# A change to a kernel

A Trainium2 kernel in Tile for eight cores. Each change is traced through the code before it is run; then its result is given, and at the end why.

## The inputs

From the reference program:

~~~python
kernel_name = 'mk_seq_preln_d1_jaxref_r2_aa6592'
_drawn_inputs = setup_float32
def setup_float32(seed: int=0):
    np.random.seed(seed)
    _w = jnp.asarray
    def _L0_attn_setup():
        import jax, jax.numpy as jnp
        import numpy as np
        BATCH, SEQ, D_MODEL = (4, 1024, 512)
        D_STATE, D_CONV = (16, 4)
        def _silu(u):
            return u * jax.nn.sigmoid(u)
        key = jax.random.key(0)
        ks = jax.random.split(key, 6)
        s = 0.02
        x = jax.random.normal(ks[0], (BATCH, SEQ, D_MODEL), jnp.float32)
        in_proj_w = jax.random.normal(ks[1], (2 * D_MODEL, D_MODEL), jnp.float32) * s
        conv_w = jax.random.normal(ks[2], (D_MODEL, D_CONV), jnp.float32) * s
        conv_b = jax.random.normal(ks[3], (D_MODEL,), jnp.float32) * s
        x_proj_w = jax.random.normal(ks[4], (2 * D_STATE + 1, D_MODEL), jnp.float32) * s
        A_log = jnp.log(jnp.broadcast_to(jnp.arange(1, D_STATE + 1, dtype=jnp.float32), (D_MODEL, D_STATE)))
        D_param = jnp.ones((D_MODEL,), jnp.float32)
        out_proj_w = jax.random.normal(ks[5], (D_MODEL, D_MODEL), jnp.float32) * s
        return {'x': x, 'in_proj_w': in_proj_w, 'conv_w': conv_w, 'conv_b': conv_b, 'x_proj_w': x_proj_w, 'A_log': A_log, 'D_param': D_param, 'out_proj_w': out_proj_w}
    _L0_attn_in = _L0_attn_setup()
    def _L0_ffn_setup():
        import jax, jax.numpy as jnp
        import numpy as np
        TOP_K = 2
        EPS = 1e-10
        key = jax.random.key(0)
        k1, k2, k3, k4 = jax.random.split(key, 4)
        B, S, H, E = (4, 1024, 512, 8)
        tokens = jax.random.normal(k1, (B, S, H), dtype=jnp.float32)
        router_w = jax.random.normal(k2, (E, H), dtype=jnp.float32) * (1.0 / np.sqrt(H))
        router_b = jax.random.normal(k3, (E,), dtype=jnp.float32) * 0.01
        expert_weights = jax.random.normal(k4, (E, H, H), dtype=jnp.float32) * (1.0 / np.sqrt(H))
        return {'tokens': tokens, 'router_w': router_w, 'router_b': router_b, 'expert_weights': expert_weights}
    _L0_ffn_in = _L0_ffn_setup()
    _d = {'L0_attn_x': _L0_attn_in['x'], 'L0_attn_in_proj_w': _L0_attn_in['in_proj_w'], 'L0_attn_conv_w': _L0_attn_in['conv_w'], 'L0_attn_conv_b': _L0_attn_in['conv_b'], 'L0_attn_x_proj_w': _L0_attn_in['x_proj_w'], 'L0_attn_A_log': _L0_attn_in['A_log'], 'L0_attn_D_param': _L0_attn_in['D_param'], 'L0_attn_out_proj_w': _L0_attn_in['out_proj_w'], 'L0_ffn_router_w': _L0_ffn_in['router_w'], 'L0_ffn_router_b': _L0_ffn_in['router_b'], 'L0_ffn_expert_weights': _L0_ffn_in['expert_weights']}
    _x0 = _d['L0_attn_x']
    _d['L0_attn_x'] = jax.random.normal(jax.random.fold_in(jax.random.key(0), 1), (8, 1024, 512), dtype=_x0.dtype)
    del _x0
    return _d
def setup_float32(seed=0):
    import zlib
    import numpy as np
    out = dict(_drawn_inputs(seed))
    spreads = {'L0_attn_D_param': (1.0, 0.6)}
    factors = {'L0_attn_in_proj_w': 2.886,
     'L0_attn_conv_w': 3.533,
     'L0_attn_conv_b': 3.38,
     'L0_attn_x_proj_w': 8.0,
     'L0_attn_A_log': 8.0,
     'L0_attn_out_proj_w': 2.727}
    for name, (base, spread) in spreads.items():
        noise = np.random.default_rng([zlib.crc32(name.encode()), seed]).standard_normal(out[name].shape)
        drawn = base * np.exp(spread * noise) if base else spread * noise
        out[name] = jnp.asarray(drawn.astype(out[name].dtype))
    for name, factor in factors.items():
        out[name] = (out[name] * factor).astype(out[name].dtype)
    return out
def setup_inputs():
    return {k: jnp.asarray(v).astype(jnp.bfloat16) for k, v in setup_float32(0).items()}
~~~

## The kernel

This version passes the check below.

~~~python
from contextlib import ExitStack
from concourse import mybir, bass
import concourse.tile as tile
from concourse.libnrt import PhysicalAddress, logical_to_physical_core_id, get_dma_mask_from_physical
BF = mybir.dt.bfloat16
F32 = mybir.dt.float32
U32 = mybir.dt.uint32
ALU = mybir.AluOpType
AF = mybir.ActivationFunctionType
ET = mybir.EngineType
L, D, NS, NE, DT = 1024, 512, 16, 8, 4
CHUNKS = [384, 384, 256]
PIECES = [3, 3, 1, 1]
LA, LAG, NDBD, NH, STAG, HST, REST = 12, 8, 28, 5, 12, 18, 10
LM = max(CHUNKS)
LN_EPS = 1e-5
EPS = 1e-10
def input_shard_spec():
    return {"L0_attn_x": (("core_a", "core_b", "hbm"), None, None)}
def route(arm, r_src, r_dst):
    base = arm.logical - arm.logical % 8
    s = logical_to_physical_core_id(base + r_src, arm.node_id_4)
    d = logical_to_physical_core_id(base + r_dst, arm.node_id_4)
    pa = PhysicalAddress.from_phys(d, node_id=arm.node_id_4)
    return pa, get_dma_mask_from_physical(s, d)
class Streams:
    def __init__(self):
        self.items = []
    def add(self, gen, delay=1):
        self.items.append([gen, delay])
    def tick(self):
        for it in list(self.items):
            it[1] -= 1
            if it[1] <= 0:
                try:
                    it[1] = next(it[0]) or 1
                except StopIteration:
                    self.items.remove(it)
    def drain(self, n=2000):
        while self.items:
            self.tick()
            n -= 1
            assert n, "streams stuck"
class Banks:
    def __init__(self, pool):
        self.pool, self.tags, self.count, self.owner, self.turn = pool, ["mm"], {}, {}, 0
    def free(self):
        return any(self.count.get(t, 0) < 2 for t in self.tags)
    def take(self, shape, dtype=F32):
        self.turn += 1
        order = self.tags[self.turn % len(self.tags):] + self.tags[:self.turn % len(self.tags)]
        tag = min(order, key=lambda t: self.count.get(t, 0))
        self.count[tag] = self.count.get(tag, 0) + 1
        assert self.count[tag] <= 2
        tl = self.pool.tile(shape, dtype, name=tag, tag=tag, bufs=2)
        self.owner[id(tl)] = (tag, tl)
        return tl
    def drop(self, tl):
        tag, _ = self.owner.pop(id(tl))
        self.count[tag] -= 1
    @property
    def live(self):
        return sum(self.count.values())
def kernel(tc, ins, outs):
    nc = tc.nc
    V, A, P, T, S = nc.vector, nc.scalar, nc.gpsimd, nc.tensor, nc.sync
    x_in = ins["L0_attn_x"]
    out = outs[0]
    NCH = len(CHUNKS)
    NL = L // 128
    starts = [sum(CHUNKS[:i]) for i in range(NCH)]
    with (
        tc.sbuf_pool(name="const", bufs=1) as cp,
        tc.sbuf_pool(name="work", bufs=1) as wp,
        tc.psum_pool(name="psum", bufs=1) as pp,
        tc.tile_pool(name="dram", bufs=1, space=bass.MemoryType.DRAM) as dp,
    ):
        def w_tile(shape, dtype, name, bufs):
            return wp.tile(shape, dtype, name=name, tag=name, bufs=bufs)
        resp = [cp.tile([128, n, D], BF, name=f"x{i}") for i, n in enumerate(PIECES)]
        xt = res = [resp[i][:, j] for i, n in enumerate(PIECES) for j in range(n)]
        win = cp.tile([128, DT, 2 * D], BF, name="win")
        cw = cp.tile([128, DT, 4], BF, name="cw")
        cb = cp.tile([128, DT], BF, name="cb")
        alog = cp.tile([128, DT, NS], BF, name="alog")
        dpar = cp.tile([128, DT], BF, name="dpar")
        wxr = cp.tile([33, D], BF, name="wxr")
        wo = cp.tile([128, DT, D], BF, name="wo")
        rwr = cp.tile([NE, D], BF, name="rwr")
        rb = cp.tile([1, NE], BF, name="rb")
        wexp = cp.tile([128, NE, DT, D], BF, name="wexp")
        ident = cp.tile([128, 128], BF, name="ident")
        identf = cp.tile([128, 128], F32, name="identf")
        zero = cp.tile([128, 128], BF, name="zero")
        ones = cp.tile([128, 128], BF, name="ones")
        epst = cp.tile([128, 1], F32, name="epst")
        iota = cp.tile([128, 2, NE], F32, name="iota")
        carry = cp.tile([128, DT, NS], BF, name="carry")
        cbf = cp.tile([128, DT], F32, name="cbf")
        nega = cp.tile([128, DT, NS], F32, name="nega")
        cdiag = cp.tile([128, DT, 4, 128], BF, name="cdiag")
        ddiag = cp.tile([128, DT, 128], BF, name="ddiag")
        wx = cp.tile([128, DT, 33], BF, name="wx")
        rw = cp.tile([128, DT, NE], BF, name="rw")
        mhi = cp.tile([128, DT, NE], BF, name="mhi")
        mlo = cp.tile([128, DT, NE], BF, name="mlo")
        srep = cp.tile([128, NE], F32, name="srep")
        rbrep = cp.tile([128, NE], F32, name="rbrep")
        xrh = cp.tile([128, NL, NE], BF, name="xrh")
        xrl = cp.tile([128, NL, NE], BF, name="xrl")
        xs = cp.tile([128, DT, 4 + LM], BF, name="xs")
        banks = Banks(pp)
        bg = Streams()
        st = [dict() for _ in CHUNKS]
        live = {}
        daq = []
        wd = [NS * n for n in CHUNKS]
        zd = [None] + [dp.tile([128, wd[c] + 1], BF, name=f"zd{c}") for c in range(1, NCH)]
        x2live, kpos, moeq = [0], [0], [0]
        def load_x(t):
            S.dma_start(out=xt[t], in_=x_in[0, t * 128:(t + 1) * 128, :])
        def early_loads():
            for t in range(CHUNKS[0] // 128):
                load_x(t)
            S.dma_start_transpose(win[:, :, 0:D], ins["L0_attn_in_proj_w"][0:D, :])
            S.dma_start(out=wxr[:], in_=ins["L0_attn_x_proj_w"][:, :])
            S.dma_start(out=cw[:], in_=ins["L0_attn_conv_w"].rearrange("(t p) k -> p t k", p=128))
            with nc.allow_non_contiguous_dma(reason="small per-channel vectors"):
                S.dma_start(out=cb[:], in_=ins["L0_attn_conv_b"].rearrange("(t p) -> p t", p=128))
                S.dma_start(out=dpar[:], in_=ins["L0_attn_D_param"].rearrange("(t p) -> p t", p=128))
            S.dma_start(out=alog[:], in_=ins["L0_attn_A_log"].rearrange("(t p) n -> p t n", p=128))
            S.dma_start_transpose(win[:, :, D:2 * D], ins["L0_attn_in_proj_w"][D:2 * D, :])
            for t in range(CHUNKS[0] // 128, NL):
                load_x(t)
        lt = {}
        def late_loads():
            yield 10
            for c in range(1, NCH):
                with nc.allow_non_contiguous_dma(reason="one element a row"):
                    S.dma_start(out=zd[c][:, wd[c]:wd[c] + 1], in_=zero[:, 0:1])
                for q in range(4):
                    w = wd[c] // 4
                    S.dma_start(out=zd[c][:, q * w:(q + 1) * w].rearrange("p (j w) -> p j w", w=128),
                                in_=zero[:].unsqueeze(1).to_broadcast([128, w // 128, 128]))
                    yield 1
            S.dma_start(out=rwr[:], in_=ins["L0_ffn_router_w"][:, :])
            S.dma_start(out=rb[:], in_=ins["L0_ffn_router_b"].rearrange("(o e) -> o e", o=1))
            lt["won"] = w_tile([128, DT, D], BF, "xe", 3)
            S.dma_start(out=lt["won"][:], in_=ins["L0_attn_out_proj_w"].rearrange("(t p) d -> p t d", p=128))
            yield 2
            for h in range(2):
                lt["xT", h] = w_tile([128, DT, L // 2], BF, "xe", 3)
                S.dma_start_transpose(lt["xT", h][:], x_in[0, h * (L // 2):(h + 1) * (L // 2), :])
                yield 2
            S.dma_start_transpose(wo[:], ins["L0_attn_out_proj_w"][:, :])
            yield 2
            bg.add(setup_router(), 4)
            for e in range(NE):
                S.dma_start(out=wexp[:, e], in_=ins["L0_ffn_expert_weights"][e].rearrange("(t p) d -> p t d", p=128))
                yield 2
        def early_consts():
            A.preload_act_table_set("natural_log_exp_and_others")
            P.memset(ident[:], 0.0)
            P.affine_select(out=ident[:], in_=ident[:], compare_op=ALU.not_equal, fill=1.0, base=0,
                            pattern=[[-1, 128]], channel_multiplier=1)
            P.memset(epst[:], LN_EPS)
            P.memset(ones[:], 1.0)
            P.memset(zero[:], 0.0)
            P.memset(xs[:, :, 0:4], 0.0)
            for e in range(NE):
                P.memset(iota[:, :, e:e + 1], float(e))
            P.tensor_copy(identf[:], ident[:])
        def diag_consts():
            for dt in range(DT):
                P.affine_select(out=cdiag[:, dt], in_=cw[:, dt].unsqueeze(2).to_broadcast([128, 4, 128]),
                                compare_op=ALU.is_equal, fill=0.0, base=0, pattern=[[0, 4], [-1, 128]], channel_multiplier=1)
            P.affine_select(out=ddiag[:], in_=dpar[:].unsqueeze(2).to_broadcast([128, DT, 128]),
                            compare_op=ALU.is_equal, fill=0.0, base=0, pattern=[[0, DT], [-1, 128]], channel_multiplier=1)
        spare = []
        def spin(n):
            for _ in range(0 if kpos[0] == NK - 1 and moeq[0] < NL - CHUNKS[-1] // 128 else n):
                T.matmul(spare[-1], ident[:], ident[:], start=True, stop=True)
        def lag(n):
            yield n + min(4, (len(daq) + 1) // 2)
        def need_bank():
            while not banks.free():
                yield 1
        def setup_router():
            yield from need_bank()
            ps = banks.take([128, DT, NE], BF)
            for dt in range(DT):
                T.transpose(ps[:, dt], rwr[:, dt * 128:(dt + 1) * 128], ident[0:NE, 0:NE])
            yield 1
            A.copy(rw[:], ps[:])
            banks.drop(ps)
            yield 2
            yield from need_bank()
            ps = banks.take([128, DT + 2, NE])
            for dt in range(DT):
                for ot in range(DT):
                    T.matmul(ps[:, dt], lt["won"][:, ot, dt * 128:(dt + 1) * 128], rw[:, ot], start=ot == 0, stop=ot == DT - 1)
            for dt in range(DT):
                T.matmul(ps[:, DT], ones[:], rw[:, dt], start=dt == 0, stop=dt == DT - 1)
            T.matmul(ps[:, DT + 1], ones[0:1, :], rb[:], start=True, stop=True)
            yield 2
            A.copy(mhi[:], ps[:, 0:DT])
            A.copy(srep[:], ps[:, DT])
            A.copy(rbrep[:], ps[:, DT + 1])
            yield 4
            V.tensor_tensor(mlo[:], ps[:, 0:DT], mhi[:], ALU.subtract)
            banks.drop(ps)
            yield 1
            yield from need_bank()
            ps = banks.take([128, NL, NE])
            for t in range(NL):
                h, o = divmod(t, NL // 2)
                for dt in range(DT):
                    T.matmul(ps[:, t], lt["xT", h][:, dt, o * 128:(o + 1) * 128], rw[:, dt], start=dt == 0, stop=dt == DT - 1)
                if t % 2:
                    yield 1
            yield 1
            A.copy(xrh[:], ps[:])
            yield 12
            V.tensor_tensor(xrl[:], ps[:], xrh[:], ALU.subtract)
            banks.drop(ps)
        def head(c):
            first = c == 0
            Lc, l0 = CHUNKS[c], starts[c]
            NT = Lc // 128
            s = st[c]
            mv = w_tile([128, NT, 2], F32, "mv", 2)
            r = w_tile([128, NT], F32, "rstd", 2)
            for t in range(NT):
                bs = w_tile([128, 6], F32, "bs", 4)
                V.bn_stats(bs[:], xt[l0 // 128 + t])
                V.bn_aggr(mv[:, t], bs[:])
                yield 1
            yield 1
            while live.get("hold"):
                yield 1
            A.activation(r[:], mv[:, :, 1], AF.Ln, bias=epst[:])
            A.activation(r[:], r[:], AF.Exp, scale=-0.5)
            if first:
                A.preload_act_table_set("silu_and_others")
            yield from lag(1)
            xnT = w_tile([128, DT, Lc], BF, "xnT", 2)
            tps, xns = {}, {}
            for t in range(NT + 2):
                if t < NT:
                    xns[t] = w_tile([128, D], BF, "xn", 3)
                    V.tensor_scalar(xns[t][:], xt[l0 // 128 + t], mv[:, t, 0:1], r[:, t:t + 1], ALU.subtract, ALU.mult)
                if not first:
                    if t < NT:
                        S.dma_start_transpose(xnT[:, :, t * 128:(t + 1) * 128], xns[t][:])
                    else:
                        yield 1
                    yield 1
                    continue
                if 1 <= t <= NT:
                    yield from need_bank()
                    if first:
                        spin(9)
                    tps[t - 1] = banks.take([128, DT, 128], BF)
                    for dt in range(DT):
                        T.transpose(tps[t - 1][:, dt], xns[t - 1][:, dt * 128:(dt + 1) * 128], ident[:])
                if t >= 2:
                    (V.tensor_copy if first and t % 2 else A.copy)(xnT[:, :, (t - 2) * 128:(t - 1) * 128], tps[t - 2][:])
                    banks.drop(tps[t - 2])
                yield 1
            if first:
                V.tensor_copy(cbf[:], cb[:])
                ps = banks.take([128, DT, 64], BF)
                for dt in range(DT):
                    T.transpose(ps[:, dt, 0:33], wxr[:, dt * 128:(dt + 1) * 128], ident[0:33, 0:33])
                V.tensor_copy(wx[:], ps[:, :, 0:33])
                banks.drop(ps)
            else:
                Lp = CHUNKS[c - 1]
            while live.get("convdone", -1) < c - 1:
                yield 1
            if not first:
                V.tensor_copy(xs[:, :, 0:4], xs[:, :, Lp:Lp + 4])
            pend = None
            def evac():
                et, ps = pend
                (V.tensor_copy if first and et % 2 else A.copy)(xs[:, et, 4:4 + Lc], ps[:])
                banks.drop(ps)
            def proj(off):
                yield from need_bank()
                ps = banks.take([128, Lc])
                for dt in range(DT):
                    T.matmul(ps[:], win[:, dt, off:off + 128], xnT[:, dt], start=dt == 0, stop=dt == DT - 1)
                    if dt == 1 and not first:
                        yield 1
                return ps
            for et in range(DT):
                ps = yield from proj(et * 128)
                if pend:
                    evac()
                pend = (et, ps)
                yield 1
            evac()
            yield 1
            xc = s["xc"] = w_tile([128, DT, Lc], BF, "xc", 3)
            zs = s["zs"] = w_tile([128, DT, Lc], BF, "zs", 3)
            def conv(et):
                yield from need_bank()
                ps = banks.take([128, Lc])
                for k in range(4):
                    T.matmul(ps[:], cdiag[:, et, k], xs[:, et, 1 + k:1 + k + Lc], start=k == 0, stop=k == 3)
                A.activation(xc[:, et], ps[:], AF.Silu, bias=cbf[:, et:et + 1])
                banks.drop(ps)
            def zproj(et):
                yield from need_bank()
                ps = banks.take([128, Lc])
                for dt in range(DT):
                    T.matmul(ps[:], win[:, dt, D + et * 128:D + (et + 1) * 128], xnT[:, dt], start=dt == 0, stop=dt == DT - 1)
                if first:
                    V.tensor_copy(zs[:, et], ps[:])
                else:
                    A.activation(zs[:, et], ps[:], AF.Silu)
                banks.drop(ps)
            def silus(fs):
                while live.get("hold") or len(daq) > 1 or kpos[0] < live.get("rest", 0):
                    yield 1
                live["hold"] = True
                A.preload_act_table_set("silu_and_others")
                if c == 1:
                    z0 = st[0]["zs"]
                    A.activation(z0[:], z0[:], AF.Silu)
                    live["z0"] = True
                for f in fs:
                    if f is zproj:
                        live["convdone"] = c
                    for et in range(DT):
                        yield from f(et)
                        yield 1 + et % 2
                A.preload_act_table_set("natural_log_exp_and_others")
                live["hold"] = False
                live["rest"] = kpos[0] + REST
            if first:
                for et in range(DT):
                    yield from conv(et)
                A.preload_act_table_set("natural_log_exp_and_others")
                for et in range(DT):
                    yield from zproj(et)
                live["convdone"] = 0
            else:
                yield from silus([conv, zproj])
            if not first:
                xcT = s["xcT"] = w_tile([128, NT, D], BF, "xcT", 3)
                for dt in range(DT):
                    S.dma_start_transpose(xcT[:, :, dt * 128:(dt + 1) * 128], xc[:, dt])
            yield 1
            yield from need_bank()
            pr = banks.take([128, NT, 33])
            for t in range(NT):
                for dt in range(DT):
                    T.matmul(pr[:, t], xc[:, dt, t * 128:(t + 1) * 128], wx[:, dt], start=dt == 0, stop=dt == DT - 1)
            yield 1
            sq, sa = w_tile([128, NT, 1], F32, "sq", 2), w_tile([128, NT, 1], F32, "sa", 2)
            A.activation(sa[:], pr[:, :, 32:33], AF.Abs)
            A.activation(sa[:], sa[:], AF.Exp, scale=-1.0)
            A.activation(sa[:], sa[:], AF.Ln, bias=1.0)
            yield from lag(1)
            yield from need_bank()
            pc = banks.take([NS, Lc])
            for dt in range(DT):
                T.matmul(pc[:], wx[:, dt, NS:2 * NS], xc[:, dt], start=dt == 0, stop=dt == DT - 1)
            yield 1
            V.scalar_tensor_tensor(sq[:], pr[:, :, 32:33], 0.0, sa[:], ALU.max, ALU.add)
            dB = s["dB"] = w_tile([128, NS, NT], BF, "dB", 3)
            V.tensor_tensor(dB[:].rearrange("p n t -> p t n"), pr[:, :, 0:NS], sq[:].to_broadcast([128, NT, NS]), ALU.mult)
            banks.drop(pr)
            ct = w_tile([NS, Lc], BF, "ct", 1)
            A.copy(ct[:], pc[:])
            banks.drop(pc)
            cd = dp.tile([NS, Lc], BF, name=f"cd{c}")
            S.dma_start(out=cd[:], in_=ct[:])
            s["cd"], s["crep"] = cd, []
            bg.add(dbd_stream(c))
            bg.add(crep_stream(c))
            if first:
                bg.tick()
            yield 1
            yield from need_bank()
            dr = banks.take([128, Lc])
            for t in range(NT):
                T.matmul(dr[:, t * 128:(t + 1) * 128], sq[:, t].to_broadcast([128, 128]), identf[:], start=True, stop=True)
            if first:
                xcT = s["xcT"] = w_tile([128, NT, D], BF, "xcT", 3)
            s["yg"] = w_tile([128, DT, Lc], BF, "yg", 2)
            def xtr(t):
                ps = banks.take([128, DT, 128], BF)
                for dt in range(DT):
                    T.transpose(ps[:, dt], xc[:, dt, t * 128:(t + 1) * 128], ident[:])
                return ps
            def xcp(t, ps):
                (V.tensor_copy if first else A.copy)(xcT[:, t], ps[:].rearrange("p a b -> p (a b)"))
                banks.drop(ps)
            if first:
                A.activation(nega[:], alog[:], AF.Exp)
                V.tensor_scalar(nega[:], nega[:], -1.0, None, ALU.mult)
            yield 1
            o = 0 if first else 1
            dl = s["dl"] = w_tile([128, o + Lc], F32, "dl", 3)
            if o:
                A.mul(dl[:, 0:1], epst[:], 0.0)
            A.copy(dl[:, o:o + Lc], dr[:])
            banks.drop(dr)
            yield 1
            if first:
                for t in range(NT):
                    yield from need_bank()
                    ps = xtr(t)
                    yield 1
                    xcp(t, ps)
            s["ready"] = True
        def crep_stream(c):
            s = st[c]
            for n in range(0, NS, 2):
                while c and live.get("crepfree", 0) <= c * 8 + n // 2 - 9:
                    yield 1
                cr = w_tile([128, 2, CHUNKS[c]], BF, "crep", 9)
                for j in range(2):
                    S.dma_start(out=cr[:, j], in_=s["cd"][n + j:n + j + 1, :].to_broadcast([128, CHUNKS[c]]))
                s["crep"].append(cr)
                if c:
                    yield 1
            if c == 0:
                bg.add(late_loads())
        def dbd_stream(c):
            s = st[c]
            s["dbd"] = {}
            NT = CHUNKS[c] // 128
            if c:
                with nc.allow_non_contiguous_dma(reason="diagonal elements"):
                    S.dma_start(out=zd[c][:, 0:wd[c]].rearrange("p (j w) -> p j w", w=128)[:, :, 0],
                                in_=s["dB"][:].rearrange("p n t -> p (n t)"))
                view = zd[c][:].flatten()[0:128 * wd[c]].rearrange("(p w) -> p w", w=wd[c])
            for n in range(NS):
                while c * NS + n - NDBD >= live.get("dbdfree", 0):
                    yield 1
                db = w_tile([128, NT, 128], BF, "dbd", NDBD)
                if c:
                    S.dma_start(out=db[:].rearrange("p t w -> p (t w)"), in_=view[:, n * NT * 128:(n + 1) * NT * 128])
                else:
                    P.affine_select(out=db[:], in_=s["dB"][:, n, :].unsqueeze(2).to_broadcast([128, NT, 128]),
                                    compare_op=ALU.is_equal, fill=0.0, base=0,
                                    pattern=[[0, NT], [-1, 128]], channel_multiplier=1)
                s["dbd"][n] = db
                if n >= 5 or c:
                    left = 64 * c - kpos[0] - 6
                    yield max(1, min(4, left // (NS - n))) if c else 1
        KEYS = [(c, dt, n) for c in range(NCH) for dt in range(DT) for n in range(NS)]
        NK = len(KEYS)
        def bgen(k):
            if k >= NK:
                return
            c, dt, n = KEYS[k]
            s, Lc = st[c], CHUNKS[c]
            while n not in s["dbd"]:
                bg.tick()
            b = live["b", k] = pp.tile([128, 512], F32, name="b", tag="b", bufs=2)
            o = 1 if c else 0
            if c:
                T.matmul(b[:, 0:1], ident[:], carry[:, dt, n:n + 1], start=True, stop=True)
            for t in range(Lc // 128):
                T.matmul(b[:, o + t * 128:o + (t + 1) * 128], s["xcT"][:, t, dt * 128:(dt + 1) * 128], s["dbd"][n][:, t], start=True, stop=True)
            if c == 0 and not banks.live:
                spare[0] = b[:, 384:512]
                spin(1)
            if dt == DT - 1:
                live["dbdfree"] = c * NS + n + 1
        def da_flush():
            for _ in range(2):
                if daq and not live.get("hold"):
                    da(daq.pop(0))
        def da(k):
            if k >= NK:
                return
            c, dt, n = KEYS[k]
            W = CHUNKS[c] + (c > 0)
            dA = live["dA", k] = w_tile([128, W], F32, "dA", LA + 2)
            A.activation(dA[:], st[c]["dl"][:, 0:W], AF.Exp, scale=nega[:, dt, n:n + 1])
        def scan(k):
            c, dt, n = KEYS[k]
            Lc = CHUNKS[c]
            if n % 2 == 0:
                live["h", k // 2] = live["hs", k // 2] = w_tile([128, 2, Lc + (c > 0)], BF, "h", NH)
            h = live["h", k // 2]
            W = Lc + (c > 0)
            V.tensor_tensor_scan(h[:, n % 2], live.pop(("dA", k))[:], live.pop(("b", k))[:, 0:W], 0.0, ALU.mult, ALU.add)
        def save(k):
            c, dt, n = KEYS[k]
            if n % 2 and c < NCH - 1:
                A.copy(carry[:, dt, n - 1:n + 1], live["hs", k // 2][:, :, CHUNKS[c] - (c == 0)])
            live.pop(("hs", k // 2), None)
        def hmul(k):
            c, dt, n = KEYS[k]
            hc = live["hc", k // 2] = w_tile([128, 2, CHUNKS[c]], BF, "hc", NH)
            E = V if k == NK - 1 else P
            E.tensor_tensor(hc[:], live.pop(("h", k // 2))[:, :, (c > 0):], st[c]["crep"][n // 2][:], ALU.mult)
            if dt == DT - 1:
                live["crepfree"] = c * 8 + n // 2 + 1
        def ysum(k):
            if not 0 <= k < NK:
                return
            c, dt, n = KEYS[k]
            if n == 0:
                live["y", c, dt] = pp.tile([128, CHUNKS[c]], F32, name="y", tag="y", bufs=2)
                T.matmul(live["y", c, dt][:], ddiag[:, dt], st[c]["xc"][:, dt], start=True, stop=False)
            y = live["y", c, dt]
            T.matmul(y[:], ident[:], live["hc", k // 2][:, n % 2], start=False, stop=n == NS - 1)
            if n == NS - 1:
                live["gate"] = (c, dt)
        def gate():
            if "gate" in live:
                while not live.get("z0"):
                    bg.tick()
                    da_flush()
                c, dt = live.pop("gate")
                V.tensor_tensor(st[c]["yg"][:, dt], live.pop(("y", c, dt))[:], st[c]["zs"][:, dt], ALU.mult)
                if dt == DT - 1:
                    bg.add(post(c), 2)
        def chain(c, t, tail):
            s = st[c]
            gt = starts[c] // 128 + t
            ts = slice(t * 128, (t + 1) * 128)
            sm = lambda n, name, d=F32: w_tile([128, n], d, name, 3)
            while x2live[0] >= 2 and not tail:
                yield 1
            x2live[0] += 1
            xtag = "y" if tail else "x2"
            x2 = pp.tile([128, D], F32, name=xtag, tag=xtag, bufs=2)
            T.matmul(x2[:], ident[:], xt[gt], start=True, stop=False)
            for dt in range(DT):
                T.matmul(x2[:], s["yg"][:, dt, ts], wo[:, dt], start=False, stop=dt == DT - 1)
            yield 1
            yield from need_bank()
            lg = banks.take([128, NE])
            T.matmul(lg[:], ident[:], xrh[:, gt], start=True, stop=False)
            T.matmul(lg[:], ident[:], xrl[:, gt], start=False, stop=False)
            for dt in range(DT):
                T.matmul(lg[:], s["yg"][:, dt, ts], mhi[:, dt], start=False, stop=False)
                T.matmul(lg[:], s["yg"][:, dt, ts], mlo[:, dt], start=False, stop=dt == DT - 1)
            if tail:
                spin(16)
            yield 2
            bs, mv = w_tile([128, 6], F32, "bs2", 3), sm(2, "mv2")
            V.bn_stats(bs[:], x2[:])
            V.bn_aggr(mv[:], bs[:])
            yield 1
            while live.get("hold"):
                yield 1
            r, nmr, lt1, lgs = sm(1, "r2"), sm(1, "nmr"), sm(NE, "lt1"), sm(NE, "lgs")
            A.activation(r[:], mv[:, 1:2], AF.Ln, bias=epst[:])
            V.scalar_tensor_tensor(lt1[:], srep[:], mv[:, 0:1], lg[:], ALU.mult, ALU.subtract, reverse1=True)
            banks.drop(lg)
            A.activation(r[:], r[:], AF.Exp, scale=-0.5)
            yield from lag(1)
            V.scalar_tensor_tensor(nmr[:], mv[:, 0:1], -1.0, r[:], ALU.mult, ALU.mult)
            V.scalar_tensor_tensor(lgs[:], lt1[:], r[:], rbrep[:], ALU.mult, ALU.add)
            yield 1
            xn = w_tile([128, D], BF, "xn2", 2)
            A.activation(xn[:], x2[:], AF.Identity, bias=nmr[:], scale=r[:])
            m8, ix, negm = sm(8, "m8"), sm(8, "ix", U32), sm(1, "negm")
            V.max(m8[:], lgs[:])
            if tail:
                spin(12)
            yield from lag(1)
            A.mul(negm[:], m8[:, 0:1], -1.0)
            V.max_index(ix[:], m8[:], lgs[:])
            yield from need_bank()
            tp = banks.take([128, DT, 128], BF)
            for ht in range(DT):
                T.transpose(tp[:, ht], xn[:, ht * 128:(ht + 1) * 128], ident[:])
            while live.get("hold"):
                yield 1
            ex, sz, e2 = sm(NE, "ex"), sm(2, "sz"), sm(2, "e2")
            A.activation(ex[:], lgs[:], AF.Exp, bias=negm[:], accum_out=sz[:, 1:2])
            A.activation(e2[:], m8[:, 0:2], AF.Exp, bias=negm[:], accum_out=sz[:, 0:1])
            yield from lag(1)
            mk = w_tile([128, 2, NE], F32, "mk", 3)
            yield 1
            V.tensor_tensor(mk[:], iota[:], ix[:, 0:2].unsqueeze(2).to_broadcast([128, 2, NE]), ALU.is_equal)
            xnT = w_tile([128, DT, 128], BF, "xn2T", 2)
            A.copy(xnT[:], tp[:])
            banks.drop(tp)
            yield 1
            s_, Z = sz[:, 0:1], sz[:, 1:2]
            dm, g, cc, cf = sm(2, "dm"), sm(1, "g"), sm(2, "cc2"), sm(NE, "cf", BF)
            V.scalar_tensor_tensor(dm[:, 0:1], Z, EPS, s_, ALU.mult, ALU.add)
            V.scalar_tensor_tensor(dm[:, 1:2], dm[:, 0:1], EPS, s_, ALU.mult, ALU.max)
            yield 1
            V.reciprocal(dm[:], dm[:])
            if tail:
                spin(12)
            V.tensor_scalar(g[:], dm[:, 0:1], s_, EPS, ALU.mult, ALU.mult)
            V.tensor_scalar(cc[:], e2[:], dm[:, 1:2], None, ALU.mult)
            yield 1
            V.scalar_tensor_tensor(cc[:], cc[:], g[:], cc[:], ALU.mult, ALU.add)
            V.tensor_tensor(mk[:], mk[:], cc[:].unsqueeze(2).to_broadcast([128, 2, NE]), ALU.mult)
            yield 1
            V.tensor_tensor(cf[:], mk[:, 0], mk[:, 1], ALU.add)
            yield 1
            cr = w_tile([128, NE, 128], BF, "cr", 2)
            def crmm(hf):
                ps = banks.take([128, 4, 128])
                for j in range(4):
                    e = hf * 4 + j
                    T.matmul(ps[:, j], cf[:, e:e + 1].to_broadcast([128, 128]), ident[:], start=True, stop=True)
                return ps
            xes = []
            bg.add(moe(c, t, x2, xes, tail), 1)
            for hf in range(2):
                yield from need_bank()
                ps = crmm(hf)
                yield 1
                A.copy(cr[:, hf * 4:(hf + 1) * 4], ps[:])
                banks.drop(ps)
                yield from lag(1)
                while live.get("xe", 0) >= 3:
                    yield 1
                live["xe"] = live.get("xe", 0) + 1
                xe = w_tile([128, 4, DT, 128], BF, "xe", 3)
                V.tensor_tensor(xe[:], xnT[:].unsqueeze(1).to_broadcast([128, 4, DT, 128]),
                                cr[:, hf * 4:(hf + 1) * 4].unsqueeze(2).to_broadcast([128, 4, DT, 128]), ALU.mult)
                xes.append(xe)
        def moe(c, t, x2, xes, tail):
            gt = starts[c] // 128 + t
            step = 4 if tail else 2
            while moeq[0] != gt:
                yield 1
            for i0 in range(0, NE * DT, step):
                while i0 // (4 * DT) >= len(xes):
                    yield 1
                for i in range(i0, i0 + step):
                    e, ht = divmod(i, DT)
                    T.matmul(x2[:], xes[e // 4][:, e % 4, ht], wexp[:, e, ht], start=False,
                             stop=i == NE * DT - 1, skip_group_check=True)
                if (i0 + step) % (4 * DT) == 0:
                    live["xe"] -= 1
                yield 1
            moeq[0] += 1
            yield 1
            A.copy(res[gt], x2[:])
            x2live[0] -= 1
            i = next(i for i in range(len(PIECES)) if pstart[i] + PIECES[i] > gt)
            if gt == pstart[i] + PIECES[i] - 1:
                gather(i)
        def post(c):
            tail = c == NCH - 1
            banks.tags = ["mm"]
            while banks.count.get("x2", 0):
                yield 1
            if tail:
                spare.append(pp.tile([128, 128], F32, name="b", tag="b", bufs=2)[:])
            if tail:
                old, bg.items = bg.items, []
            for t in range(CHUNKS[c] // 128):
                bg.add(chain(c, t, tail), 1 + t * (1 if tail else STAG))
            if tail:
                bg.items = bg.items + old
            yield 1
        pstart = [sum(PIECES[:i]) for i in range(len(PIECES))]
        recv = [dp.tile([7, 128, n, D], BF, name=f"recv{i}") for i, n in enumerate(PIECES)]
        link = []
        def gather(i):
            cc = link[0]
            rows = slice(pstart[i] * 128, (pstart[i] + PIECES[i]) * 128)
            for arm in tc.SwitchCoreId([ET.Pool, ET.SP], n=128):
                rank = arm.logical % 8
                if rank:
                    pa, mask = route(arm, rank, 0)
                    cc.remote_dma(recv[i][rank - 1], resp[i][:], remote_sem=cc.sems[i],
                                  pid=pa.pnc, routing_id=pa.rid, dma_engine_mask=mask)
                else:
                    if i == 0:
                        cc.wait_entry_barrier(synchronizes=[])
                    S.dma_start(out=out[0, rows, :].rearrange("(t p) f -> p t f", p=128), in_=resp[i][:])
                    n = sum(bin(route(arm, r, 0)[1]).count("1") for r in range(1, 8))
                    cc.wait_inc(cc.sems[i], n, acquire=[recv[i][:]])
                    if PIECES[i] == 1:
                        S.dma_start(out=out[1:8, rows, :], in_=recv[i][:].rearrange("r p o f -> r p (o f)"))
                        continue
                    for r in range(7):
                        S.dma_start(out=out[r + 1, rows, :].rearrange("(t p) f -> p t f", p=128), in_=recv[i][r])
        with tc.manual_schedule(engines={ET.Activation, ET.DVE, ET.PE, ET.Pool, ET.SP}), ExitStack() as stack:
            early_loads()
            early_consts()
            spare.append(pp.tile([128, 128], F32, name="b", tag="b", bufs=2)[:])
            spin(44)
            diag_consts()
            banks.tags = ["mm", "x2", "y"]
            for _ in head(0):
                pass
            banks.tags = ["mm", "x2"]
            def zg():
                yield from st[0]["zgate"]()
                s0done.append(1)
            def start(c, gen):
                while c > 2 and KEYS[min(kpos[0], NK - 1)][0] < c - 2:
                    yield 1
                yield from gen
            for c in range(1, NCH):
                bg.add(start(c, head(c)), 2 + HST * (c - 1))
            bgen(0)
            for k in range(LA):
                da(k)
            for k in range(NK + LAG + 1):
                if k < NK:
                    c, dt, n = KEYS[k]
                    kpos[0] = k
                    if k == 108:
                        link.append(stack.enter_context(tc.collective(
                            replica_groups=[list(range(8))], shared_outs=[t[:] for t in recv], sems=len(PIECES))))
                    if k + LA < NK:
                        cl = KEYS[k + LA][0]
                        while not st[cl].get("ready"):
                            bg.tick()
                    bgen(k + 1)
                    daq.append(k + LA)
                    da_flush()
                    while ("dA", k) not in live:
                        bg.tick()
                        da_flush()
                    scan(k)
                    if k % 2 == 0 and k:
                        save(k - 1)
                    if n % 2 == 1:
                        hmul(k)
                ysum(k - LAG)
                if k % 16 != (NS - 1 + LAG) % 16 or k >= NK:
                    if (k % 16 == (NS + 1 + LAG) % 16 and k > 32) or k == 37 or k >= NK:
                        gate()
                if k < NK:
                    bg.tick()
            bg.drain()
~~~

## The check

Each version is built for the chip and then run in the instruction-level simulator with its race detector on. The run must end, and the outputs must be finite and agree with the reference within bounds. A version can fail by a data race, a semaphore race, a deadlock, NaN or inf, wrong values, a read of memory that it has not written, or a refusal by the build. The simulator fills memory that was never written with NaN and refuses most reads of bytes that still belong to an earlier tile. Tile gives a tile its slot at its first write; tiles of one tag take their slots in the order in which the code first writes them, while other ready work may be reordered; a deadlock over slots is found when the kernel is built. The race detector takes semaphore waits and drains, with what follows from them, as order. Queue order serves between TensorE's matmuls and transposes, except in the row-tile case below; on another engine it does not order a compute instruction's write after an earlier compute instruction's read, whatever the distance. It also counts as data races, when nothing orders them, two engines on one PSUM bank and 32-partition quadrant, reads included; two matmuls from different row tiles of one tiling mode into one bank and quadrant; and two Pool instructions in which different Q7 cores both read or both write the same 16 partitions, the cores being counted from each operand's start partition. A wait on an engine's compute instruction covers its earlier compute instructions. Most reads of SBUF or PSUM bytes last written under another tensor's name are refused, padding included.

## Change 1, to the kernel above

~~~diff
--- before.py
+++ after.py
@@ -11,7 +11,7 @@
 L, D, NS, NE, DT = 1024, 512, 16, 8, 4
 CHUNKS = [384, 384, 256]
 PIECES = [3, 3, 1, 1]
-LA, LAG, NDBD, NH, STAG, HST, REST = 12, 8, 28, 5, 12, 18, 10
+LA, LAG, NDBD, NH, STAG, HST, REST = 12, 5, 28, 5, 6, 18, 10
 LM = max(CHUNKS)
 LN_EPS = 1e-5
 EPS = 1e-10
@@ -522,7 +522,7 @@
                 c, dt = live.pop("gate")
                 V.tensor_tensor(st[c]["yg"][:, dt], live.pop(("y", c, dt))[:], st[c]["zs"][:, dt], ALU.mult)
                 if dt == DT - 1:
-                    bg.add(post(c), 2)
+                    bg.add(post(c), 1)
         def chain(c, t, tail):
             s = st[c]
             gt = starts[c] // 128 + t
@@ -536,7 +536,6 @@
             T.matmul(x2[:], ident[:], xt[gt], start=True, stop=False)
             for dt in range(DT):
                 T.matmul(x2[:], s["yg"][:, dt, ts], wo[:, dt], start=False, stop=dt == DT - 1)
-            yield 1
             yield from need_bank()
             lg = banks.take([128, NE])
             T.matmul(lg[:], ident[:], xrh[:, gt], start=True, stop=False)
@@ -592,16 +591,19 @@
             dm, g, cc, cf = sm(2, "dm"), sm(1, "g"), sm(2, "cc2"), sm(NE, "cf", BF)
             V.scalar_tensor_tensor(dm[:, 0:1], Z, EPS, s_, ALU.mult, ALU.add)
             V.scalar_tensor_tensor(dm[:, 1:2], dm[:, 0:1], EPS, s_, ALU.mult, ALU.max)
-            yield 1
+            if t:
+                yield 1
             V.reciprocal(dm[:], dm[:])
             if tail:
                 spin(12)
             V.tensor_scalar(g[:], dm[:, 0:1], s_, EPS, ALU.mult, ALU.mult)
             V.tensor_scalar(cc[:], e2[:], dm[:, 1:2], None, ALU.mult)
-            yield 1
+            if t:
+                yield 1
             V.scalar_tensor_tensor(cc[:], cc[:], g[:], cc[:], ALU.mult, ALU.add)
             V.tensor_tensor(mk[:], mk[:], cc[:].unsqueeze(2).to_broadcast([128, 2, NE]), ALU.mult)
-            yield 1
+            if t:
+                yield 1
             V.tensor_tensor(cf[:], mk[:, 0], mk[:, 1], ALU.add)
             yield 1
             cr = w_tile([128, NE, 128], BF, "cr", 2)
~~~

### Trace

1. The diff, hunk by hunk.
   - Constants: `LAG` 8 to 5 and `STAG` 12 to 6. `LAG` enters `ysum(k - LAG)`, the loop bound `NK + LAG + 1` and both gate conditions, so it touches tags "hc" and "y", the key `live["gate"]` and the `yg` columns. `STAG` sets the delay between the chains of one chunk.
   - `bg.add(post(c), 1)`: post starts one tick earlier.
   - `chain`: the `yield 1` between the x2 matmuls and the `lg` matmuls is removed.
   - `chain`: three `yield 1` become `if t: yield 1`, in the DVE sequence on `dm`, `cc`, `mk`, `cf`.
   - No shape, pool size, tag or semaphore count changes.

2. Does `ysum` now run before its `hc` exists? `hmul(k)` runs at odd n and creates `live["hc", k // 2]`. Pair p is created at k = 2p+1. `ysum(2p)` runs at k = 2p+5 and `ysum(2p+1)` at k = 2p+6.
   - First trip: pair 0 is made at k = 1 and used at k = 5 and 6.
   - Last trip: pair 95 is made at k = 191, and `ysum(191)` runs at k = 196.
   - The loop runs to k = 197, so every key is summed.
   - Between making and using a pair, two or three newer pairs are made, against NH = 5 slots, so the ring has room. This closes.

3. Does each accumulated `y` still reach its gate? The writer of the request is `if n == NS - 1: live["gate"] = (c, dt)`. It is one dictionary key, not a queue. Key 16m+15 is summed at k = 16m+15+5 = 16m+20, that is at k % 16 = 4. The consumer is
   `if k % 16 != (NS - 1 + LAG) % 16 or k >= NK:` then `if (k % 16 == (NS + 1 + LAG) % 16 and k > 32) or k == 37 or k >= NK: gate()`.
   With LAG = 5 these residues are (15+5) % 16 = 4 and (17+5) % 16 = 6. By hand:
   - k = 20: `ysum(15)` sets `live["gate"] = (0, 0)`. The residue is 4, so there is no gate call.
   - k = 22: the residue is 6, but `k > 32` is false, and k is neither 37 nor at least NK = 192. There is no gate call.
   - k = 23 to 35: no residue of 6 occurs, and 37 is not reached. There is no gate call.
   - k = 36: `ysum(31)` is key (0, 1, 15) and sets `live["gate"] = (0, 1)`. The value (0, 0) is overwritten.
   - k = 37: `ysum(32)` comes first, then `gate()` pops (0, 1) and writes `yg[:, 1]`.
   - k = 38: the residue is 6 and k > 32, but `"gate" in live` is false, so nothing happens.

   The request (0, 0) is therefore lost.

4. Was this also so with LAG = 8? There the request (0, 0) is set at k = 23. The residue for the call is (17+8) % 16 = 9, so k = 25 is skipped by `k > 32`. The special `k == 37` then pops (0, 0), and (0, 1) is set only at k = 39 and popped at k = 41. The literal 37 lay inside the window from 23 to 39. With LAG = 5 the window is 20 to 36, and 37 falls one trip outside it. The disagreement comes from the change.

5. Are any other requests lost?
   - (0, 2) is set at k = 52 and gated at 54.
   - (0, 3) is set at 68 and gated at 70.
   - (1, 0) is set at 84 and gated at 86.
   - (2, 2) is set at 180 and gated at 182.
   - (2, 3) is set at 196, where `k >= NK` calls the gate.

   Only (0, 0) is lost. `post(0)` is still added at k = 70, since that depends on dt == 3 alone.

6. Does anything else write `st[0]["yg"][:, 0]`? The tile is made by `s["yg"] = w_tile([128, DT, Lc], BF, "yg", 2)` in `head(0)`. Its only writer is the `V.tensor_tensor(st[c]["yg"][:, dt], ...)` in `gate()`. No memset covers it. It is the first of two "yg" slots, so no earlier tile of that tag left bytes there. The 384 bf16 columns of dt = 0, which is 768 bytes a partition, have no writer at all.

7. Who reads those bytes? `chain(0, 0, False)` issues `T.matmul(x2[:], s["yg"][:, dt, ts], wo[:, dt], ...)` for dt = 0 to 3. With dt = 0 the stationary operand is the unwritten part, columns 0 to 127. The `lg` matmuls against `mhi` and `mlo` read them again, and t = 1 and 2 read the rest. The simulator fills such memory with NaN, so the value would otherwise pass to `x2`, `lg`, the layer norm and the output. The read itself is the first event.

8. Could the lost gate stall the kernel before that read? `y` has two slots: (0, 0) in A and (0, 1) in B.
   - (0, 2) is first written by `ysum(32)` at k = 37 and needs A. A's only accesses are the TensorE matmuls of (0, 0), all issued earlier, so A is released without a reader.
   - (0, 3) is first written at k = 53 and needs B, which was read at k = 37.
   - (1, 0) is first written at k = 69 and needs A, which was read by the gate of (0, 2) at k = 54.

   No cycle forms. The wait on `z0` inside `gate()` is met by `bg.tick()`, as `silus` of chunk 1 sets it. This closes.

9. Removed yields in `chain`. The `lg` matmuls now follow the x2 matmuls in the same tick unless `need_bank` yields. Both are on TensorE, into different tiles, and two live tiles never share a bank. For t = 0 the DVE operations on `dm`, `cc`, `mk` and `cf` are issued back to back. The Trainium skill's VectorE page warns that the per-operation pipeline flush does not make a same-engine read after write safe. Here Tile supplies the semaphores, and a yield never was a wait. This closes.

10. STAG = 6 lets chains of a chunk overlap more. `x2live[0] >= 2` holds back a third chain outside the tail, and `live["xe"]` bounds the live xe tiles at three. In `moe`, `moeq[0] != gt` keeps the order by gt. If two chains each hold one xe, the earlier still has a third to take, and consuming its first half lowers the count. No hold closes a cycle.

11. Weighing. The lost gate of (0, 0) follows from Python control flow alone, so it occurs on every schedule, and steps 8 to 10 show nothing that stops the kernel sooner. The fault met first is TensorE reading the dt = 0 part of chunk 0's `yg`, which nothing writes. The fill value would appear as NaN right after, so E is the neighbouring label. The forecast is a read of memory never written.

Verdict before the run: it reads memory that it has not written, or goes out of bounds (chance of passing: 2 in 100).

### Result

The version read memory that it had not written, or went out of bounds.

~~~text
concourse.bass_interp.WorkerFailure: Worker process crashed during simulation: 1 (exit code 1), 2 (exit code 1), 3 (exit code 1), 4 (exit code 1), 5 (exit code 1), 6 (exit code 1), 7 (exit code 1), 8 (exit code 1)
Worker 1 raised RuntimeError: Attempt to read data for sbuf tensor yg_449 (id: 70) accessed memory that's uninitialized
(The other workers' errors are in this exception's `raised`, and on stderr.)
~~~

## Trying a fix

Step 3 already found this fault: request (0, 0), set at k = 20, is overwritten at k = 36 before the literal `k == 37` reaches `gate()`. The message's `yg_449` is chunk 0's `yg`, whose dt = 0 columns step 6 shows unwritten. The repair must gate between 20 and 35.

~~~diff
--- before.py
+++ after.py
@@ -735,5 +735,5 @@
                 ysum(k - LAG)
                 if k % 16 != (NS - 1 + LAG) % 16 or k >= NK:
-                    if (k % 16 == (NS + 1 + LAG) % 16 and k > 32) or k == 37 or k >= NK:
+                    if (k % 16 == (NS + 1 + LAG) % 16 and k > 32) or k == 29 + LAG or k >= NK:
                         gate()
                 if k < NK:
~~~

At k = 34 the gate writes column block 0 before (0, 1) replaces the key at 36; k = 38 then gates (0, 1). Counted by ticks, `z0` is set near k = 22, so `gate()` need not spin. The PSUM slot is read before (0, 2) claims it at 37. The risk left is what the first fault hid: closer chains under `STAG` 6 sharing two banks, though chunk 2's hold ends near k = 66, before `post(0)`, and `gather(0)` falls well after k = 108. Chance of passing: 82 in 100.

The patched version passed the check.

The pass confirms that `k == 29 + LAG`, now k = 34, gates (0, 0) in time. The patch cures the fault: the missing product is computed. It keeps every line of the change and no hunk was run alone; it was not run on a chip. "The repair must gate between 20 and 35" is too strong: a list of pending requests would also keep (0, 0). With the list alone its gate would come at k = 37, after `ysum(32)` has asked for a `y` slot, and that version was not run. For the edited line the range is 21 to 35, because the outer condition shuts out k = 20. The ticks given for `z0` and chunk 2's hold are hand counts that the pass does not show.

## Why change 1 failed

`live["gate"]` holds one pending request, so each must be popped before `ysum` sets the next; the code, not the check, loses the other. Before the change `LAG` = 8 put the first two requests at k = 23 and 39, and the literal 37 fell between them.

A chip would be harmed: the code never computes that quarter of `yg`, so stale SBUF bytes would enter `x2` and the router logits (not run).

The trace in hindsight. Steps 3, 4 and 6 decided it, and they hold. One count is false. Step 2 says "two or three newer pairs are made": pair p is made at k = 2p+1 and last used at 2p+6, and only the pairs of 2p+3 and 2p+5 come between, so two; five slots still suffice. The first result settles the order between an uninitialized read and NaN in favour of the read. It also bears out step 8 on slots: a deadlock over slots is found at the build, and this version was built and ran. It does not by itself settle step 9, since the run stopped; the patched version keeps the removed yields and passes, which supports its closing.

To carry over. When a lag constant changes, recompute by hand every literal trip number and guard tied to it, and check that a single-entry pending slot is consumed before its next assignment.
